# A change to a kernel

A Trainium2 kernel in Tile for eight cores. Each change is traced through the code before it is run; then its result is given, and at the end why.

## The inputs

From the reference program:

~~~python
kernel_name = 'mk_seq_postln_d1_jaxref_r8_5f2724'
_drawn_inputs = setup_float32
def setup_float32(seed: int=0):
    np.random.seed(seed)
    _w = jnp.asarray
    def _L0_attn_setup():
        import jax, jax.numpy as jnp
        import numpy as np
        D_MODEL = 128
        N_HEADS = 16
        HEAD_DIM = D_MODEL // N_HEADS
        key = jax.random.key(0)
        ks = jax.random.split(key, 5)
        x = jax.random.normal(ks[0], (2, 256, D_MODEL), dtype=jnp.float32)
        s_in = 1.0 / np.sqrt(D_MODEL)
        qkv_w = jax.random.uniform(ks[1], (3 * D_MODEL, D_MODEL), jnp.float32, -s_in, s_in)
        qkv_b = jax.random.uniform(ks[2], (3 * D_MODEL,), jnp.float32, -s_in, s_in)
        out_w = jax.random.uniform(ks[3], (D_MODEL, D_MODEL), jnp.float32, -s_in, s_in)
        out_b = jax.random.uniform(ks[4], (D_MODEL,), jnp.float32, -s_in, s_in)
        return {'x': x, 'qkv_w': qkv_w, 'qkv_b': qkv_b, 'out_w': out_w, 'out_b': out_b}
    _L0_attn_in = _L0_attn_setup()
    def _L0_ffn_setup():
        import jax, jax.numpy as jnp
        import numpy as np
        E = 8
        TOPK = 2
        def _moe_forward(x, Wg, W1, W2, W3):
            B, S, D = x.shape
            xt = x.reshape(-1, D)
            T = xt.shape[0]
            logits = xt @ Wg.T
            scores = jax.nn.softmax(logits, axis=-1)
            w, idx = jax.lax.top_k(scores, TOPK)
            w = w / (w.sum(axis=-1, keepdims=True) + 1e-20)
            cw = jnp.zeros((T, E), xt.dtype).at[jnp.arange(T)[:, None], idx].add(w)
            h = jax.nn.silu(jnp.einsum('td,ehd->teh', xt, W1)) * jnp.einsum('td,ehd->teh', xt, W3)
            out = jnp.einsum('teh,edh->ted', h, W2)
            y = jnp.einsum('te,ted->td', cw, out)
            return y.reshape(B, S, D)
        key = jax.random.key(0)
        k0, k1, k2, k3, k4 = jax.random.split(key, 5)
        B, S, D, H = (1, 256, 128, 352)
        scale = 0.02
        x = jax.random.normal(k0, (B, S, D), jnp.float32)
        Wg = jax.random.normal(k1, (E, D), jnp.float32) * scale
        W1 = jax.random.normal(k2, (E, H, D), jnp.float32) * scale
        W2 = jax.random.normal(k3, (E, D, H), jnp.float32) * scale
        W3 = jax.random.normal(k4, (E, H, D), jnp.float32) * scale
        return {'x': x, 'Wg': Wg, 'W1': W1, 'W2': W2, 'W3': W3}
    _L0_ffn_in = _L0_ffn_setup()
    _d = {'L0_attn_x': _L0_attn_in['x'], 'L0_attn_qkv_w': _L0_attn_in['qkv_w'], 'L0_attn_qkv_b': _L0_attn_in['qkv_b'], 'L0_attn_out_w': _L0_attn_in['out_w'], 'L0_attn_out_b': _L0_attn_in['out_b'], 'L0_ffn_Wg': _L0_ffn_in['Wg'], 'L0_ffn_W1': _L0_ffn_in['W1'], 'L0_ffn_W2': _L0_ffn_in['W2'], 'L0_ffn_W3': _L0_ffn_in['W3']}
    _x0 = _d['L0_attn_x']
    _d['L0_attn_x'] = jax.random.normal(jax.random.fold_in(jax.random.key(0), 1), (32, 256, 128), dtype=_x0.dtype)
    del _x0
    return _d
def setup_float32(seed=0):
    import zlib
    import numpy as np
    out = dict(_drawn_inputs(seed))
    spreads = {}
    factors = {'L0_ffn_Wg': 8.0, 'L0_ffn_W1': 8.0, 'L0_ffn_W2': 8.0, 'L0_ffn_W3': 8.0}
    for name, (base, spread) in spreads.items():
        noise = np.random.default_rng([zlib.crc32(name.encode()), seed]).standard_normal(out[name].shape)
        drawn = base * np.exp(spread * noise) if base else spread * noise
        out[name] = jnp.asarray(drawn.astype(out[name].dtype))
    for name, factor in factors.items():
        out[name] = (out[name] * factor).astype(out[name].dtype)
    return out
def setup_inputs():
    return {k: jnp.asarray(v).astype(jnp.bfloat16) for k, v in setup_float32(0).items()}
~~~

## The kernel

This version passes the check below.

~~~python
import numpy as np
import ml_dtypes
import concourse.bass as bass
from concourse import mybir
from contextlib import ExitStack
F32 = mybir.dt.float32
BF = mybir.dt.bfloat16
I32 = mybir.dt.int32
U32 = mybir.dt.uint32
ACT = mybir.ActivationFunctionType
ALU = mybir.AluOpType
AX = mybir.AxisListType
ET = mybir.EngineType
NB = 4
S = 256
T = NB * S
D = 128
H = 16
E = 8
HID = 352
NF = E * HID // 128
SCALE = 1.0 / float(np.sqrt(8.0))
SAFE = 60.0
NS = 5
PATHB = (1, 4, 6, 9)
YLAG = 4
EPS = 1e-5
def input_shard_spec():
    return {"L0_attn_x": (("core_a", "core_b", "hbm"), None, None)}
def _consts():
    p = np.arange(128)
    cf = np.zeros((128, 48), np.float32)
    for j in range(4):
        cf[:, j] = (p % 32) // 8 == j
        cf[:, 4 + j] = ((p % 32) // 8 == (j + 1) % 4) & (p % 8 == 0)
    cf[:, 8] = EPS
    cf[:, 16:32] = (p[:, None] // 8 == np.arange(16)[None, :])
    cf[:, 32:40] = np.arange(8)[None, :]
    cf[:, 40:48] = np.arange(8)[None, :]
    cb = np.zeros((128, 256), np.float32)
    cb[:, :128] = np.eye(128)
    cb[:, 128:] = np.eye(128) - 1.0 / 128
    neg = np.where(p[None, :] > p[:, None], np.float32(-3e38), np.float32(0)).astype(np.float32)
    return cf, cb.astype(ml_dtypes.bfloat16), neg
def kernel(tc, ins, outs):
    nc = tc.nc
    with ExitStack() as es:
        _body(tc, nc, es, ins, outs[0])
def _body(tc, nc, es, ins, out):
    x = ins["L0_attn_x"][:, :, :].flatten_outer_dims()
    cf_np, cb_np, neg_np = _consts()
    cf_d = nc.inline_tensor(cf_np, name="cf_d")
    cb_d = nc.inline_tensor(cb_np, name="cb_d")
    neg_d = nc.inline_tensor(neg_np, name="neg_d")
    sb = es.enter_context(tc.tile_pool(name="sb", bufs=1))
    wk = es.enter_context(tc.tile_pool(name="wk", bufs=2))
    psm = es.enter_context(tc.tile_pool(name="psm", bufs=1, space=bass.MemoryType.PSUM))
    psa_cm = tc.tile_pool(name="psa", bufs=2, space=bass.MemoryType.PSUM)
    psa = psa_cm.__enter__()
    def big():
        return psa.tile([128, 2, 512], F32, name="big", tag="big", bufs=2)
    turn = [0, 0, True]
    def slot(tag, i, shape, dt):
        turn[i] += 1
        if turn[2] and turn[i] % 2 == 0:
            return psa.tile(shape, dt, name=tag + "b", tag=tag + "b", bufs=1)
        return psm.tile(shape, dt, name=tag, tag=tag, bufs=1)
    def misc(shape, dt=F32):
        return slot("misc", 0, shape, dt)
    def acc(shape):
        return slot("acc", 1, shape, F32)
    kept = {}
    def pt(name, b, shape, dt):
        if (name, b) not in kept:
            kept[name, b] = sb.tile(shape, dt, name="%s%d" % (name, b))
        return kept[name, b]
    xT = sb.tile([128, T], BF, name="xT")
    qkvn = sb.tile([128, 3, 128], BF, name="qkvn")
    cb = sb.tile([128, 256], BF, name="cb")
    cf = sb.tile([128, 48], F32, name="cf")
    bqkv = sb.tile([128, 3], BF, name="bqkv")
    wo = sb.tile([128, 128], BF, name="wo")
    wg = sb.tile([8, 128], BF, name="wg")
    bo = sb.tile([128, 1], BF, name="bo")
    w1t = sb.tile([128, E * HID], BF, name="w1t")
    w3t = sb.tile([128, E * HID], BF, name="w3t")
    w2n = sb.tile([128, E, HID], BF, name="w2n")
    w2t = sb.tile([128, NF, 128], BF, name="w2t")
    neg = sb.tile([128, 128], F32, name="neg")
    nc.sync.dma_start_transpose(xT[:, None, :], x)
    nc.scalar.dma_start(out=cb[:], in_=cb_d[:, :])
    nc.scalar.dma_start(out=qkvn[:], in_=ins["L0_attn_qkv_w"][:, :].rearrange("(c p) d -> p c d", p=128))
    nc.gpsimd.dma_start(out=cf[:], in_=cf_d[:, :])
    nc.gpsimd.dma_start(out=bqkv[:], in_=ins["L0_attn_qkv_b"][:].rearrange("(c p) -> p c", p=128))
    nc.sync.dma_start(out=wo[:], in_=ins["L0_attn_out_w"][:, :])
    nc.sync.dma_start(out=wg[:], in_=ins["L0_ffn_Wg"][:, :])
    nc.sync.dma_start(out=bo[:], in_=ins["L0_attn_out_b"][:].rearrange("(p c) -> p c", c=1))
    nc.sync.dma_start_transpose(w1t[:, None, :], ins["L0_ffn_W1"][:, :, :].flatten_outer_dims())
    nc.sync.dma_start_transpose(w3t[:, None, :], ins["L0_ffn_W3"][:, :, :].flatten_outer_dims())
    nc.sync.dma_start(out=w2n[:], in_=ins["L0_ffn_W2"][:, :, :].rearrange("e d h -> d e h"))
    nc.sync.dma_start(out=neg[:], in_=neg_d[:, :])
    nc.sync.dma_start_transpose(w2t[:], w2n[:].rearrange("d e h -> d (e h)"))
    ident = cb[:, 0:128]
    QK = sb.tile([128, NB, 2, S], BF, name="QK")
    Qp = sb.tile([128, 4, T], BF, name="Qp")
    SQ = sb.tile([128, NB, 2, S], BF, name="SQ")
    CG = sb.tile([128, 144], BF, name="CG")
    WO2 = sb.tile([128, 144], BF, name="WO2")
    brow = sb.tile([1, 144], BF, name="brow")
    flag = sb.tile([1, 1], I32, name="flag")
    qkvT = sb.tile([128, 3, 128], BF, name="qkvT")
    warm = sb.tile([1, 8], F32, name="warm")
    dummy = sb.tile([128, 512], BF, name="dummy")
    ones1 = sb.tile([1, 128], BF, name="ones1")
    VV = sb.tile([128, 4 * NB, 8, 18], BF, name="VV")
    mask = sb.tile([128, 64], BF, name="mask")
    nmask = sb.tile([128, 64], BF, name="nmask")
    hsum = sb.tile([128, 32], BF, name="hsum")
    identf = sb.tile([128, 128], F32, name="identf")
    mhalf = sb.tile([128, 2, 1], F32, name="mhalf")
    def setup():
        nc.vector.memset(warm[:], 0.0)
        nc.scalar.activation(warm[:], warm[:], ACT.Exp)
        nc.vector.memset(dummy[:], 0.0)
        nc.vector.memset(ones1[:], 1.0)
        nc.vector.memset(mhalf[:], -0.5)
        nc.gpsimd.memset(mask[:], 3e38)
        nc.gpsimd.memset(nmask[:], 0.0)
        for hf in (slice(0, 64), slice(64, 128)):
            nc.gpsimd.affine_select(out=nmask[hf, :], in_=nmask[hf, :], pattern=[[1, 64]], base=0, channel_multiplier=-1, compare_op=ALU.is_ge, fill=-3e38)
            nc.gpsimd.affine_select(out=mask[hf, :], in_=mask[hf, :], pattern=[[1, 64]], base=0, channel_multiplier=-1, compare_op=ALU.is_ge, fill=0.0)
        nc.vector.memset(VV[:, 0:4], 0.0)
        nc.vector.memset(VV[0:64, 0:4, :, 8:9], 1.0)
        nc.vector.memset(VV[64:128, 0:4, :, 17:18], 1.0)
        nc.gpsimd.memset(VV[:, 4:16], 0.0)
        nc.gpsimd.memset(VV[0:64, 4:16, :, 8:9], 1.0)
        nc.gpsimd.memset(VV[64:128, 4:16, :, 17:18], 1.0)
        wps = big()
        for i in range(7):
            nc.tensor.matmul(wps[:, 0, :], lhsT=dummy[:, 0:128], rhs=dummy[:], start=True, stop=True)
    def setup2():
        nc.gpsimd.memset(hsum[:], 0.0)
        nc.gpsimd.tensor_copy(out=hsum[:, 0:16], in_=cf[:, 16:32])
        nc.gpsimd.tensor_copy(out=identf[:], in_=ident)
    def prep_w():
        pw = misc([128, 3, 128], BF)
        for c in range(3):
            nc.tensor.transpose(pw[:, c, :], qkvn[:, c, :], ident)
        nc.vector.tensor_copy(out=qkvT[:], in_=pw[:])
    held = {}
    def qk_pe(b):
        for w in range(2):
            pq = held["qk", b, w] = misc([128, S])
            nc.tensor.matmul(pq[:], lhsT=qkvT[:, w, :], rhs=xT[:, b * S:b * S + S], start=True, stop=True)
    def qk_cp(b, w, act=False):
        pq = held.pop(("qk", b, w))
        if act:
            nc.scalar.activation(QK[:, b, w, :], pq[:], ACT.Identity, bias=bqkv[:, w:w + 1])
        else:
            nc.vector.tensor_scalar(out=QK[:, b, w, :], in0=pq[:], scalar1=bqkv[:, w:w + 1], scalar2=None, op0=ALU.add)
    def pad(b, js, eng):
        cs = slice(b * S, b * S + S)
        for j in js:
            eng.tensor_scalar(out=Qp[:, j, cs], in0=QK[:, b, 0, :], scalar1=cf[:, j:j + 1], scalar2=None, op0=ALU.mult)
    def prep_v(b):
        pv = misc([128, 4, 64])
        w0 = qkvT[:, 2, :].rearrange("c (p a d) -> c a p d", a=2, d=8)
        w2 = qkvT[:, 2, :].rearrange("c (g a m) -> c a g m", g=2, a=2)
        for k in range(4):
            c0 = b * S + 64 * k
            for a in range(2):
                nc.tensor.matmul(pv[64 * a:64 * a + 64, k, :], lhsT=xT[:, c0:c0 + 64], rhs=w2[:, a] if k == 2 else w0[:, a], start=True, stop=True)
        for a in range(2):
            nc.vector.tensor_copy(out=VV[64 * a:64 * a + 64, 4 * b:4 * b + 4, :, 9 * a:9 * a + 8],
                                  in_=pv[64 * a:64 * a + 64, :, :].rearrange("p k (h d) -> p k h d", d=8))
    wgT = sb.tile([128, 8], BF, name="wgT")
    def small_w():
        nc.vector.tensor_copy(out=CG[:, 0:128], in_=cb[:, 128:256])
        pw = misc([128, 8], BF)
        nc.tensor.transpose(pw[:], wg[:], cb[0:8, 0:8])
        nc.vector.tensor_copy(out=wgT[:], in_=pw[:])
    def small_w1():
        pg = misc([128, 8])
        nc.tensor.matmul(pg[:], lhsT=cb[:, 128:256], rhs=wgT[:], start=True, stop=True)
        nc.vector.tensor_copy(out=CG[:, 128:136], in_=pg[:])
        nc.vector.tensor_tensor(out=CG[:, 136:144], in0=pg[:], in1=CG[:, 128:136], op=ALU.subtract)
    def small_w2():
        pwo = misc([128, 144])
        nc.tensor.matmul(pwo[:], lhsT=wo[:], rhs=CG[:], start=True, stop=True)
        g2 = sb.tile([128, 144], F32, name="g2")
        nc.vector.tensor_copy(out=g2[:], in_=pwo[:])
        nc.vector.tensor_copy(out=WO2[:, 0:128], in_=g2[:, 0:128])
        nc.vector.tensor_tensor(out=g2[:, 128:136], in0=g2[:, 128:136], in1=g2[:, 136:144], op=ALU.add)
        nc.vector.tensor_copy(out=WO2[:, 128:136], in_=g2[:, 128:136])
        nc.vector.tensor_tensor(out=WO2[:, 136:144], in0=g2[:, 128:136], in1=WO2[:, 128:136], op=ALU.subtract)
    def small_w3():
        pb = misc([1, 144])
        nc.tensor.matmul(pb[:], lhsT=bo[:], rhs=CG[:], start=True, stop=False)
        nc.tensor.matmul(pb[:], lhsT=bqkv[:, 2:3], rhs=WO2[:], start=False, stop=True)
        nc.vector.tensor_copy(out=brow[:], in_=pb[:])
    def bound1(b, eng):
        eng.tensor_tensor(out=SQ[:, b], in0=QK[:, b], in1=QK[:, b], op=ALU.mult)
    nmax = sb.tile([128, 1], F32, name="nmax")
    bmax = sb.tile([1, 1], F32, name="bmax")
    def bound2():
        pn = misc([128, 512])
        for b in range(NB):
            nc.tensor.matmul(pn[32 * b:32 * b + 32, :], lhsT=hsum[:], rhs=SQ[:, b].rearrange("p w q -> p (w q)"), start=True, stop=True)
        nc.vector.tensor_reduce(out=nmax[:], in_=pn[:], axis=AX.X, op=ALU.max)
    def bound3():
        pbd = misc([1, 128])
        nc.tensor.matmul(pbd[:], lhsT=nmax[:], rhs=identf[:], start=True, stop=True)
        nc.vector.tensor_reduce(out=bmax[:], in_=pbd[:], axis=AX.X, op=ALU.max)
        nc.vector.tensor_scalar(out=flag[:], in0=bmax[:], scalar1=SAFE / SCALE, scalar2=None, op0=ALU.is_le)
    def g_s(k, Kp=None):
        b, r = k // NS, k % NS
        jj, gg = r // 2, r % 2
        Sp = big()
        def mm(o, g, j, kt, start):
            rg = slice(32 * g, 32 * g + 32)
            k0 = b * S + 64 * kt
            lhsT = QK[rg, b, 1, 64 * kt:64 * kt + 64] if Kp is None else Kp[rg, j, k0:k0 + 64]
            nc.tensor.matmul(o, lhsT=lhsT, rhs=Qp[rg, j, k0:(b + 1) * S], start=start, stop=True, skip_group_check=True)
        if r == 4:
            for j in range(4):
                for g in (0, 1, 2, 3):
                    mm(Sp[64 * (g % 2):64 * (g % 2) + 64, g // 2, 128 * j:128 * j + 128], g, j, 2, True)
        else:
            for pi in range(2):
                v = Sp[:, pi, :].rearrange("p (u q) -> p u q", u=2)[:, :, 0:64]
                nc.tensor.matmul(v, lhsT=ident, rhs=nmask[:, None, :].to_broadcast([128, 2, 64]), start=True, stop=False, skip_group_check=True)
                nc.tensor.matmul(Sp[:, pi, 448:512], lhsT=ident, rhs=nmask[:], start=False, stop=False, skip_group_check=True)
            for kt, c0 in ((0, 0), (1, 256), (3, 448)):
                for a in range(2):
                    for pi in range(2):
                        mm(Sp[64 * a:64 * a + 64, pi, c0:c0 + S - 64 * kt], 2 * gg + pi, 2 * jj + a, kt, False)
        return Sp
    Ps, Os = {}, {}
    def g_exp(k, Sp):
        P = Ps[k] = wk.tile([128, 2, 512], BF, name="P", tag="P", bufs=4)
        nc.scalar.activation(P[:].rearrange("p i q -> p (i q)"), Sp[:].rearrange("p i q -> p (i q)"), ACT.Exp, scale=SCALE)
    def g_mask(k):
        P = Ps[k]
        if k % NS == 4:
            v = P[:].rearrange("p i (j q) -> p (i j) q", j=4)[:, :, 0:64]
            nc.vector.tensor_tensor(out=v, in0=v, in1=mask[:, None, :].to_broadcast([128, 8, 64]), op=ALU.min)
    def g_av(k):
        b, r = k // NS, k % NS
        jj, gg = r // 2, r % 2
        if r == 0:
            Os[b] = acc([128, 2, 8, 18])
        O, P = Os[b], Ps[k]
        def mm(o, l, v, start=False, stop=False):
            nc.tensor.matmul(o, lhsT=l, rhs=v, start=start, stop=stop, skip_group_check=True)
        if r == 4:
            Oh = O[:, 1].rearrange("p h (a v) -> p (h a) v", a=2)
            for be in range(2):
                for j in range(4):
                    h0 = 8 * be + j
                    mm(Oh[:, h0:h0 + 5:4, :], P[:, be, 128 * j:128 * j + 128], VV[:, 4 * b + 2, 4 * be + j, :], stop=(be == 1 and j == 3))
        else:
            for pi in range(2):
                p = 2 * (2 * gg + pi) + jj
                v = [VV[:, 4 * b + kt, p, :] for kt in range(4)]
                mm(O[:, 0, p, :], P[:, pi, 0:128], v[0], start=(r == 0 and pi == 0))
                mm(O[64:128, 0, p, :], P[:, pi, 256:320], v[1])
                mm(O[:, 1, p, :], P[:, pi, 128:256], v[0])
                mm(O[:, 1, p, :], P[:, pi, 320:448], v[1])
                mm(O[64:128, 1, p, :], P[:, pi, 448:512], v[3])
    onact = set()
    def copy(b, out, in_):
        if b in onact:
            nc.scalar.copy(out=out, in_=in_)
        else:
            nc.vector.tensor_copy(out=out, in_=in_)
    def f_norm(b):
        Ov = Os[b][:].rearrange("p t h (a v) -> p t (h a) v", a=2)
        rec = wk.tile([128, 2, H, 1], F32, name="rec")
        nc.vector.reciprocal(out=rec[:], in_=Ov[:, :, :, 8:9])
        On = pt("On", b, [128, 2, 128], BF)
        nc.vector.tensor_tensor(out=On[:].rearrange("p t (h d) -> p t h d", d=8), in0=Ov[:, :, :, 0:8],
                                in1=rec[:].to_broadcast([128, 2, H, 8]), op=ALU.mult)
    def f_ot(b):
        ps = held["ot", b] = misc([128, 2, 128], BF)
        On = pt("On", b, [128, 2, 128], BF)
        for t in range(2):
            nc.tensor.transpose(ps[:, t, :], On[:, t, :], ident)
    def f_otcp(b):
        copy(b, pt("OT", b, [128, 2, 128], BF)[:], held.pop(("ot", b))[:])
    def f_r(b):
        OT = pt("OT", b, [128, 2, 128], BF)
        R = held["r", b] = misc([128, 2, 144])
        for t in range(2):
            q0 = b * S + t * 128
            nc.tensor.matmul(R[:, t, :], lhsT=OT[:, t, :], rhs=WO2[:], start=True, stop=False)
            nc.tensor.matmul(R[:, t, :], lhsT=xT[:, q0:q0 + 128], rhs=CG[:], start=False, stop=False)
            nc.tensor.matmul(R[:, t, :], lhsT=ones1[:], rhs=brow[:], start=False, stop=True)
    def f_rcp(b):
        copy(b, pt("RS", b, [128, 2, 144], F32)[:], held.pop(("r", b))[:])
    def ln_stats(srcs, mv, rstd):
        st = wk.tile([128, 2, 6], F32, name="st")
        for t in range(2):
            nc.vector.bn_stats(out=st[:, t, :], in_=srcs[t])
        for t in range(2):
            nc.vector.bn_aggr(out=mv[:, t, :], in_=st[:, t, :])
        ve = wk.tile([128, 2, 1], F32, name="ve")
        nc.vector.tensor_scalar(out=ve[:], in0=mv[:, :, 1:2], scalar1=EPS, scalar2=None, op0=ALU.add)
        nc.gpsimd.tensor_tensor(out=rstd[:], in0=ve[:], in1=mhalf[:], op=ALU.pow)
    def f_ln(b):
        RS = pt("RS", b, [128, 2, 144], F32)
        mv, rstd = pt("mv", b, [128, 2, 2], F32), pt("rstd", b, [128, 2, 1], F32)
        ln_stats([RS[:, t, 0:128] for t in range(2)], mv, rstd)
    def f_x1(b):
        RS = pt("RS", b, [128, 2, 144], F32)
        mv, rstd = pt("mv", b, [128, 2, 2], F32), pt("rstd", b, [128, 2, 1], F32)
        x1 = pt("x1", b, [128, 2, 128], BF)
        for t in range(2):
            nc.vector.tensor_scalar(out=x1[:, t, :], in0=RS[:, t, 0:128], scalar1=mv[:, t, 0:1], scalar2=rstd[:, t, :], op0=ALU.subtract, op1=ALU.mult)
    def f_x1t(b):
        px = held["x1t", b] = misc([128, 2, 128], BF)
        for t in range(2):
            nc.tensor.transpose(px[:, t, :], pt("x1", b, [128, 2, 128], BF)[:, t, :], ident)
    def f_x1tcp(b):
        copy(b, pt("x1T", b, [128, 256], BF)[:], held.pop(("x1t", b))[:].rearrange("p t q -> p (t q)"))
    def f_gate(b):
        RS, rstd = pt("RS", b, [128, 2, 144], F32), pt("rstd", b, [128, 2, 1], F32)
        L = pt("L", b, [128, 2, 8], F32)
        nc.vector.tensor_tensor(out=L[:], in0=RS[:, :, 128:136], in1=RS[:, :, 136:144], op=ALU.add)
        m8 = wk.tile([128, 2, 8], F32, name="m8")
        for t in range(2):
            nc.vector.max(out=m8[:, t, :], in_=L[:, t, :])
        top = pt("top", b, [128, 2, 8], F32)
        rest = wk.tile([128, 2, 8], F32, name="rest")
        mk = pt("mk", b, [128, 2, 8], F32)
        nc.vector.memset(top[:], 3e38)
        nc.vector.tensor_copy(out=top[:, :, 0:2], in_=m8[:, :, 0:2])
        for t in range(2):
            nc.vector.match_replace(out=rest[:, t, :], in_to_replace=top[:, t, :], in_values=L[:, t, :], imm_value=-3e38)
        nc.vector.tensor_tensor(out=mk[:], in0=rest[:], in1=L[:], op=ALU.not_equal)
        nc.vector.tensor_tensor(out=L[:], in0=L[:], in1=m8[:, :, 0:1].to_broadcast([128, 2, 8]), op=ALU.subtract)
        nc.vector.tensor_tensor(out=L[:], in0=L[:], in1=rstd[:].to_broadcast([128, 2, 8]), op=ALU.mult)
    def f_ex(b):
        ex = pt("ex", b, [128, 2, 8], F32)
        nc.scalar.activation(ex[:], pt("L", b, [128, 2, 8], F32)[:], ACT.Exp if b < 2 else ACT.Tanh, scale=1.0 if b < 2 else 0.5)
    def f_cw(b):
        mk, ex = pt("mk", b, [128, 2, 8], F32), pt("ex", b, [128, 2, 8], F32)
        if b >= 2:
            den = wk.tile([128, 2, 8], F32, name="den")
            nc.vector.tensor_scalar(out=den[:], in0=ex[:], scalar1=-1.0, scalar2=1.0, op0=ALU.mult, op1=ALU.add)
            nc.vector.reciprocal(out=den[:], in_=den[:])
            nc.vector.scalar_tensor_tensor(out=ex[:], in0=ex[:], scalar=1.0, in1=den[:], op0=ALU.add, op1=ALU.mult)
        sm = wk.tile([128, 2, 1], F32, name="sm")
        s2 = wk.tile([128, 2, 1], F32, name="s2")
        exm = wk.tile([128, 2, 8], F32, name="exm")
        nc.vector.tensor_tensor(out=exm[:], in0=ex[:], in1=mk[:], op=ALU.mult)
        nc.vector.tensor_reduce(out=sm[:], in_=ex[:], axis=AX.X, op=ALU.add)
        nc.vector.tensor_reduce(out=s2[:], in_=exm[:], axis=AX.X, op=ALU.add)
        nc.vector.scalar_tensor_tensor(out=s2[:], in0=sm[:], scalar=1e-20, in1=s2[:], op0=ALU.mult, op1=ALU.add)
        nc.vector.reciprocal(out=s2[:], in_=s2[:])
        nc.vector.tensor_tensor(out=pt("cw", b, [128, 2, 8], BF)[:], in0=exm[:], in1=s2[:].to_broadcast([128, 2, 8]), op=ALU.mult)
    cwds = [nc.dram_tensor("cwd%d" % b, [16, 128], BF) for b in range(NB)]
    def f_cwt(b):
        pc = misc([16, 128], BF)
        nc.tensor.transpose(pc[:], pt("cw", b, [128, 2, 8], BF)[:].rearrange("p t e -> p (t e)"), ident)
        cwT = pt("cwT", b, [16, 128], BF)
        nc.vector.tensor_copy(out=cwT[:], in_=pc[:])
        nc.sync.dma_start(out=cwds[b][:, :], in_=cwT[:])
        CW = pt("CW", b, [128, 2, 8, 128], BF)
        nc.sync.dma_start(out=CW[:], in_=cwds[b][:, :].rearrange("(o t e) q -> o t e q", o=1, t=2).to_broadcast([128, 2, 8, 128]))
    def f_xe(b, e0, ne, eng):
        xe, CW, x1T = pt("xe", b, [128, 2, 8, 128], BF), pt("CW", b, [128, 2, 8, 128], BF), pt("x1T", b, [128, 256], BF)
        for t in range(2):
            eng.tensor_tensor(out=xe[:, t, e0:e0 + ne], in0=CW[:, t, e0:e0 + ne], in1=x1T[:, None, 128 * t:128 * t + 128].to_broadcast([128, ne, 128]), op=ALU.mult)
    hTs, Ys = {}, {}
    def m_h(n, hh):
        b, u = n // 11, n % 11
        x1T, xe = kept["x1T", b], kept["xe", b]
        HH = hh.tile([128, 2, 512], F32, name="HH", tag="HH", bufs=3)
        for s in range(2):
            f0 = (2 * u + s) * 128
            nc.tensor.matmul(HH[:, 0, s * 256:s * 256 + 256], lhsT=w1t[:, f0:f0 + 128], rhs=x1T[:], start=True, stop=True)
        for s in range(2):
            f0 = (2 * u + s) * 128
            for lo, w in _pieces(f0):
                e = (f0 + lo) // HID
                nc.tensor.matmul(HH[lo:lo + w, 1, s * 256:s * 256 + 256], lhsT=w3t[:, f0 + lo:f0 + lo + w], rhs=xe[:, :, e, :], start=True, stop=True)
        sl = wk.tile([128, 512], BF, name="sl", tag="sl", bufs=4)
        nc.scalar.activation(sl[:], HH[:, 0, :], ACT.Silu)
        hT = hTs[n] = wk.tile([128, 2, 256], BF, name="hT", tag="hT", bufs=10)
        h = hT[:].rearrange("p s q -> p (s q)")
        if u in PATHB and n < 11 * NB - 2:
            h3 = wk.tile([128, 512], BF, name="h3", tag="h3", bufs=3)
            nc.scalar.copy(out=h3[:], in_=HH[:, 1, :])
            nc.gpsimd.tensor_tensor(out=h, in0=h3[:], in1=sl[:], op=ALU.mult)
        else:
            nc.vector.tensor_tensor(out=h, in0=HH[:, 1, :], in1=sl[:], op=ALU.mult)
    def m_y(n):
        b, u = n // 11, n % 11
        if u == 0:
            Ys[b] = acc([128, 2, 128])
            for t in range(2):
                nc.tensor.matmul(Ys[b][:, t, :], lhsT=kept["x1T", b][:, t::2], rhs=ident, start=(t == 0), stop=False, skip_group_check=True)
        for s in range(2):
            k = 2 * u + s
            for t in range(2):
                nc.tensor.matmul(Ys[b][:, t, :], lhsT=hTs[n][:, s, t::2], rhs=w2t[:, k, :], start=False, stop=(k == NF - 1 and t == 1), skip_group_check=True)
    everys = [sb.tile([128, 8, 256], BF, name="every%d" % b) for b in range(NB)]
    def fin(b):
        Y = Ys[b]
        mv, rstd = pt("mv2", b, [128, 2, 2], F32), pt("rstd2", b, [128, 2, 1], F32)
        ln_stats([Y[:, t, :] for t in range(2)], mv, rstd)
    def fin2(b, cc):
        Y = Ys[b]
        mv, rstd = pt("mv2", b, [128, 2, 2], F32), pt("rstd2", b, [128, 2, 1], F32)
        y = wk.tile([128, 2, 128], BF, name="y", tag="y", bufs=4)
        for t in range(2):
            nc.vector.tensor_scalar(out=y[:, t, :], in0=Y[:, t, :], scalar1=mv[:, t, 0:1], scalar2=rstd[:, t, :], op0=ALU.subtract, op1=ALU.mult)
        cc.remote_dma_broadcast_einops(everys[b][:], y[:].rearrange("p t d -> p (t d)"), remote_sem=cc.sems[b], repeat="R p f -> S p R f")
        cc.wait_inc(cc.sems[b], 16, acquire=[everys[b][:]])
    def store(b):
        nc.sync.dma_start(out=out[:, :, :].rearrange("(r b) (p t) d -> b p r (t d)", b=NB, t=2)[b], in_=everys[b][:])
    tasks = {}
    replay = []
    NG = NS * NB
    MS = NG + 2
    def due(step, f, *a, redo=False):
        tasks.setdefault(step, []).append((f, a))
        if redo:
            replay.append((f, a))
    due(0, setup2)
    due(0, prep_v, 0)
    due(0, qk_pe, 1)
    due(1, qk_cp, 1, 0)
    due(1, qk_cp, 1, 1)
    due(1, pad, 1, range(4), nc.gpsimd)
    due(1, bound1, 0, nc.gpsimd)
    due(2, small_w)
    due(3, small_w1)
    due(3, prep_v, 1)
    due(4, qk_pe, 2)
    due(4, qk_cp, 2, 0)
    due(4, pad, 2, range(4), nc.gpsimd)
    due(5, qk_cp, 2, 1)
    due(5, small_w2)
    due(5, bound1, 1, nc.gpsimd)
    due(6, small_w3)
    due(7, f_norm, 0)
    due(7, prep_v, 2)
    due(8, f_ot, 0, redo=True)
    due(8, f_otcp, 0, redo=True)
    due(8, bound1, 2, nc.gpsimd)
    due(9, f_r, 0, redo=True)
    due(9, f_rcp, 0, redo=True)
    due(9, f_ln, 0, redo=True)
    due(9, qk_pe, 3)
    due(9, qk_cp, 3, 0)
    due(9, qk_cp, 3, 1)
    due(9, pad, 3, range(4), nc.gpsimd)
    due(10, f_x1, 0, redo=True)
    due(10, f_gate, 0, redo=True)
    due(11, f_ex, 0, redo=True)
    due(11, f_x1t, 0, redo=True)
    due(11, f_x1tcp, 0, redo=True)
    due(12, f_norm, 1)
    due(12, f_cw, 0, redo=True)
    due(13, f_cwt, 0, redo=True)
    due(13, bound1, 3, nc.gpsimd)
    due(14, prep_v, 3)
    due(15, f_ot, 1, redo=True)
    due(15, f_otcp, 1, redo=True)
    due(16, bound2)
    due(17, f_norm, 2)
    due(17, f_r, 1, redo=True)
    due(17, f_rcp, 1, redo=True)
    due(17, f_ln, 1, redo=True)
    due(18, bound3)
    due(19, f_x1, 1, redo=True)
    due(19, f_gate, 1, redo=True)
    due(20, f_ex, 1, redo=True)
    due(20, f_x1t, 1, redo=True)
    due(20, f_x1tcp, 1, redo=True)
    due(21, f_xe, 0, 0, 4, nc.vector, redo=True)
    due(21, f_xe, 0, 4, 4, nc.vector, redo=True)
    due(22, f_norm, 3)
    m0 = MS + 1
    due(m0, f_cw, 1)
    due(m0 + 1, f_cwt, 1)
    for e in range(8):
        due(m0 + 6 + e // 2, f_xe, 1, e, 1, nc.vector if e % 4 == 3 else nc.gpsimd)
    for b in range(2, NB):
        s0 = m0 + 9 * (b - 2)
        due(s0, f_ot, b)
        due(s0 + 1, f_otcp, b)
        due(s0 + 2, f_r, b)
        due(s0 + 3, f_rcp, b)
        due(s0 + 4, f_ln, b)
        due(s0 + 6, f_x1, b)
        due(s0 + 6, f_gate, b)
        due(s0 + 7, f_ex, b)
        due(s0 + 7, f_x1t, b)
        due(s0 + 8, f_x1tcp, b)
        due(s0 + 9, f_cw, b)
        due(s0 + 10, f_cwt, b)
        for e in range(8):
            due(s0 + 15 + e // 2, f_xe, b, e, 1, nc.vector if e % 2 else nc.gpsimd)
    def run(step):
        for f, a in tasks.pop(step, []):
            f(*a)
    with tc.manual_schedule(engines={ET.PE, ET.Activation, ET.Pool, ET.DVE, ET.SP}):
        setup()
        prep_w()
        qk_pe(0)
        qk_cp(0, 1, act=True)
        qk_cp(0, 0)
        pad(0, (0, 1, 2, 3), nc.vector)
        for k in range(NG + 2):
            if k < NG:
                g_exp(k, g_s(k))
            if 1 <= k <= NG:
                g_mask(k - 1)
            if k >= 2:
                g_av(k - 2)
            run(k)
        run(MS)
        rv = nc.values_load(flag[:], engines=[ET.PE, ET.DVE, ET.Pool, ET.Activation, ET.SP], min_val=0, max_val=1,
                            skip_runtime_bounds_check_because="the flag is the result of a comparison, 0 or 1")
        with tc.If(rv < 1):
            with tc.tile_pool(name="tm", bufs=2) as tm:
                Kp = tm.tile([128, 4, T], BF, name="Kp", bufs=1)
                for j in range(4):
                    for b in range(NB):
                        nc.vector.tensor_scalar(out=Kp[:, j, b * S:b * S + S], in0=QK[:, b, 1, :], scalar1=cf[:, j:j + 1], scalar2=cf[:, 4 + j:5 + j], op0=ALU.mult, op1=ALU.add)
                _true_max(nc, tm, big, misc, Qp, Kp, neg, ident)
                for k in range(NG):
                    g_exp(k, g_s(k, Kp))
                    g_mask(k)
                    g_av(k)
                    if k % NS == NS - 1:
                        f_norm(k // NS)
                for f, a in replay:
                    f(*a)
        psa_cm.__exit__(None, None, None)
        turn[2] = False
        onact.update((1, 2, 3))
        hh = es.enter_context(tc.tile_pool(name="psh", bufs=3, space=bass.MemoryType.PSUM, reuse_waits="tile"))
        ydone, hold = 0, 0
        nsteps = 11 * NB
        with tc.collective(replica_groups=[list(range(8))], shared_outs=[e[:] for e in everys], sems=NB) as cc:
            n = 0
            while ydone < nsteps or tasks:
                if n < nsteps:
                    m_h(n, hh)
                for i in range(2):
                    if n < hold:
                        break
                    if ydone < nsteps and (ydone <= n - YLAG or n >= nsteps):
                        m_y(ydone)
                        ydone += 1
                        if ydone % 11 == 0:
                            b = ydone // 11 - 1
                            fin(b)
                            if b == NB - 1:
                                fin2(b, cc)
                                store(b)
                            else:
                                due(m0 + n + 2, fin2, b, cc)
                                due(m0 + n + 8, store, b)
                            hold = n + 3
                run(m0 + n)
                n += 1
    assert not tasks
def _pieces(f0):
    cut = -f0 % HID
    if cut == 0 or cut >= 128:
        return [(0, 128)]
    if cut == 32:
        return [(0, 32), (32, 32), (64, 64)]
    if cut == 64:
        return [(0, 64), (64, 64)]
    return [(0, 64), (64, 32), (96, 32)]
def _true_max(nc, tm, big, misc, Qp, Kp, neg, ident):
    for b in range(NB):
        for t in range(2):
            q0 = b * S + t * 128
            n = 128 * (t + 1)
            mp = tm.tile([128, 4, 128], BF, name="mp")
            nc.vector.memset(mp[:], 0.0)
            for j in range(4):
                for gg in range(2):
                    Sp = big()
                    for i in range(2):
                        rg = slice(32 * (gg * 2 + i), 32 * (gg * 2 + i) + 32)
                        nc.tensor.matmul(Sp[:, i, 0:n], lhsT=Qp[rg, j, q0:q0 + 128], rhs=Kp[rg, j, b * S:b * S + n], start=True, stop=True)
                    ms = tm.tile([128, 2, 256], F32, name="ms")
                    if t:
                        nc.vector.tensor_copy(out=ms[:, :, 0:128], in_=Sp[:, :, 0:128])
                    nc.vector.tensor_tensor(out=ms[:, :, n - 128:n], in0=Sp[:, :, n - 128:n], in1=neg[:, None, :].to_broadcast([128, 2, 128]), op=ALU.add)
                    mx = tm.tile([128, 2, 1], F32, name="mx")
                    nc.vector.tensor_reduce(out=mx[:], in_=ms[:, :, 0:n], axis=AX.X, op=ALU.max)
                    for i in range(2):
                        r = 32 * (gg * 2 + i) + 8 * ((j + 1) % 4)
                        nc.vector.tensor_scalar(out=mp[:, j, r:r + 1], in0=mx[:, i, :], scalar1=-1.0, scalar2=None, op0=ALU.mult)
            for j in range(4):
                pm = misc([128, 128])
                nc.tensor.matmul(pm[:], lhsT=mp[:, j, :], rhs=ident, start=True, stop=True)
                nc.vector.tensor_tensor(out=Qp[:, j, q0:q0 + 128], in0=pm[:], in1=Qp[:, j, q0:q0 + 128], op=ALU.add)
~~~

## The check

Each version is built for the chip and then run in the instruction-level simulator with its race detector on. The run must end, and the outputs must be finite and agree with the reference within bounds. A version can fail by a data race, a semaphore race, a deadlock, NaN or inf, wrong values, a read of memory that it has not written, or a refusal by the build. The simulator fills memory that was never written with NaN and refuses most reads of bytes that still belong to an earlier tile. Tile gives a tile its slot at its first write; tiles of one tag take their slots in the order in which the code first writes them, while other ready work may be reordered; a deadlock over slots is found when the kernel is built.

## Change 1, to the kernel above

~~~diff
--- before.py
+++ after.py
@@ -135,9 +135,11 @@
         nc.gpsimd.memset(VV[:, 4:16], 0.0)
         nc.gpsimd.memset(VV[0:64, 4:16, :, 8:9], 1.0)
         nc.gpsimd.memset(VV[64:128, 4:16, :, 17:18], 1.0)
-        wps = big()
-        for i in range(7):
-            nc.tensor.matmul(wps[:, 0, :], lhsT=dummy[:, 0:128], rhs=dummy[:], start=True, stop=True)
+        fill(8)
+    def fill(n):
+        wps = misc([128, 512])
+        for i in range(n):
+            nc.tensor.matmul(wps[:], lhsT=dummy[:, 0:128], rhs=dummy[:], start=True, stop=True)
     def setup2():
         nc.gpsimd.memset(hsum[:], 0.0)
         nc.gpsimd.tensor_copy(out=hsum[:, 0:16], in_=cf[:, 16:32])
@@ -259,14 +261,14 @@
                     h0 = 8 * be + j
                     mm(Oh[:, h0:h0 + 5:4, :], P[:, be, 128 * j:128 * j + 128], VV[:, 4 * b + 2, 4 * be + j, :], stop=(be == 1 and j == 3))
         else:
+            full, half = [], []
             for pi in range(2):
                 p = 2 * (2 * gg + pi) + jj
                 v = [VV[:, 4 * b + kt, p, :] for kt in range(4)]
-                mm(O[:, 0, p, :], P[:, pi, 0:128], v[0], start=(r == 0 and pi == 0))
-                mm(O[64:128, 0, p, :], P[:, pi, 256:320], v[1])
-                mm(O[:, 1, p, :], P[:, pi, 128:256], v[0])
-                mm(O[:, 1, p, :], P[:, pi, 320:448], v[1])
-                mm(O[64:128, 1, p, :], P[:, pi, 448:512], v[3])
+                full += [(O[:, 0, p, :], P[:, pi, 0:128], v[0]), (O[:, 1, p, :], P[:, pi, 128:256], v[0]), (O[:, 1, p, :], P[:, pi, 320:448], v[1])]
+                half += [(O[64:128, 0, p, :], P[:, pi, 256:320], v[1]), (O[64:128, 1, p, :], P[:, pi, 448:512], v[3])]
+            for i, m in enumerate(full + half if r == 0 else half + full):
+                mm(*m, start=(r == 0 and i == 0))
     onact = set()
     def copy(b, out, in_):
         if b in onact:
@@ -432,14 +434,17 @@
     due(0, qk_pe, 1)
     due(1, qk_cp, 1, 0)
     due(1, qk_cp, 1, 1)
-    due(1, pad, 1, range(4), nc.gpsimd)
+    due(1, pad, 1, (0, 1), nc.vector)
     due(1, bound1, 0, nc.gpsimd)
     due(2, small_w)
+    due(2, pad, 1, (2, 3), nc.gpsimd)
+    due(5, pad, 2, (2, 3), nc.gpsimd)
+    due(10, pad, 3, (2, 3), nc.gpsimd)
     due(3, small_w1)
     due(3, prep_v, 1)
     due(4, qk_pe, 2)
     due(4, qk_cp, 2, 0)
-    due(4, pad, 2, range(4), nc.gpsimd)
+    due(4, pad, 2, (0, 1), nc.vector)
     due(5, qk_cp, 2, 1)
     due(5, small_w2)
     due(5, bound1, 1, nc.gpsimd)
@@ -455,7 +460,7 @@
     due(9, qk_pe, 3)
     due(9, qk_cp, 3, 0)
     due(9, qk_cp, 3, 1)
-    due(9, pad, 3, range(4), nc.gpsimd)
+    due(9, pad, 3, (0, 1), nc.vector)
     due(10, f_x1, 0, redo=True)
     due(10, f_gate, 0, redo=True)
     due(11, f_ex, 0, redo=True)
@@ -509,10 +514,12 @@
     with tc.manual_schedule(engines={ET.PE, ET.Activation, ET.Pool, ET.DVE, ET.SP}):
         setup()
         prep_w()
+        fill(2)
         qk_pe(0)
         qk_cp(0, 1, act=True)
         qk_cp(0, 0)
         pad(0, (0, 1, 2, 3), nc.vector)
+        fill(4)
         for k in range(NG + 2):
             if k < NG:
                 g_exp(k, g_s(k))
~~~

### Trace

1. Hunks in the diff's order.
 - `setup`: the `big()` warm-up tile and its 7 matmuls go. `fill(n)` takes one `misc([128, 512])` tile and issues n matmuls on `dummy`; `setup` calls `fill(8)`. Touches tags `big`, `misc`, `miscb` and the counter `turn[0]`.
 - `g_av`: for r 0 to 3 the ten PV matmuls are collected into `full` (M=128) and `half` (M=64, partitions 64:128). r=0 issues full then half, other r issue half then full; `start` only at r=0, i=0. Touches the `O` bank.
 - Schedule: `pad` of batches 1, 2, 3 splits into j=(0,1) on vector at steps 1, 4, 9 and j=(2,3) on gpsimd at steps 2, 5, 10.
 - Main: `fill(2)` after `prep_w()`, `fill(4)` after `pad(0, ...)`.

2. Names and operands of `fill`. It is defined after `setup` in `_body`, but `setup()` is called much later, so the closure is bound. `dummy` gets `nc.vector.memset(dummy[:], 0.0)` earlier in `setup`, so all 128x512 bf16 elements are written before any fill reads them. Output [128, 512] F32 is 2048 bytes per partition, exactly one bank, and lhsT is 128 columns. Nobody reads the tile, and every matmul has `start=True`. Repeated writes come from TensorE alone, and the Trainium skill's PSUM page says matmuls complete in program order, so the overwrites are ordered.

3. PSUM space. `big` 2 x 2 banks, `misc`, `acc`, `miscb`, `accb` one each: 8 banks. A full-bank misc tile already exists in `bound2`, and a slot is padded to a bank anyway. The total stays 8.

4. Does the shifted alternation make a misc tile wait for a reader that comes later? Three extra allocations flip the parity. Numbering now: fill(8) is 1 (`misc`), `prep_w` 2 (`miscb`), fill(2) 3 (`misc`), `qk_pe(0)` 4 and 5, fill(4) 6, `prep_v(0)` 7, `qk_pe(1)` 8 and 9. Allocation i needs tile i-2 consumed.
 - Tile 4 needs tile 2 free: `qkvT` is copied in `prep_w`, earlier on DVE.
 - Tile 5 needs tile 3, written only by earlier PE work.
 - Tile 6 needs tile 4, read by `qk_cp(0, 0)` on DVE, placed before `fill(4)`. That copy waits on tile 4's matmul and `bqkv`, nothing later on PE.
 - Tile 7 needs tile 5, read by the ScalarE copy `qk_cp(0, 1, act=True)`, also earlier.
 - Tiles 8 and 9 need 6 and 7; `prep_v` copies 7 inside itself.

5. Middle and last trips. Tile 10 (`small_w`, step 2) needs 8, whose `qk_cp` is at step 1. `small_w1` is 11, `prep_v(1)` 12, `qk_pe(2)` 13 and 14. Tile 14 is read by `qk_cp(2, 1)` in step 5; between them only `pad` runs, which allocates nothing, and `small_w2` (15) follows. 16 is `small_w3`, 17 `prep_v(2)`, 18 `f_ot(0)`, 19 `f_r(0)`, 20 and 21 `qk_pe(3)`, copied in the same step. The last before the If is `f_x1t(1)`, number 29, copied by `f_x1tcp` in step 20. `held` is empty at the If. So every wait points backwards in the code's order, and no slot cycle appears.

6. Parity beyond the If. Inside it, 32 misc tiles in `_true_max` and 7 in the replay use both tags under either parity, and each is consumed there. After `psa_cm.__exit__` and `turn[2] = False` only `psm` serves misc. `turn[1]` is not touched by `fill`, so `Os` and `Ys` keep their banks. The removed `wps` shifts the `big` rotation by one; each `Sp` from `g_s` is read by `g_exp` in the same trip, before the slot returns two trips later.

7. `g_av` at r=0. jj=0, gg=0, so p=0 and 2. i=0 is `O[:, 0, 0, :]` from `P[:, 0, 0:128]`, `start=True`, M=128: the PSUM page says this clears the bits of the bank in all four quadrants. `O` is 2x8x18 F32 = 1152 bytes, one bank. The other full matmuls overwrite clear columns; the second `O[:, 1, p, :]` adds to the first. The halves follow and add on partitions 64:128. All ten terms are kept: lhsT slices 0:128, 128:256, 320:448, 256:320, 448:512 pair with v[0], v[0], v[1], v[1], v[3] as before.

8. `g_av` at r=1 (p=4, 6), r=2 (p=1, 3), r=3 (p=5, 7): halves first. Question: does the later full matmul erase or miscount the half? `O[64:128, 0, 4, :]` with `start=False` meets bits cleared at r=0, since no earlier r touches columns of p=4, so quadrants 2 and 3 are overwritten and their bits set. Then `O[:, 0, 4, :]` finds bits clear in quadrants 0 and 1, where it overwrites, and set in 2 and 3, where it adds. Per the PSUM page the bit belongs to a quadrant and column, and 64 is a quadrant boundary, so no inactive partitions get a false bit. On O[:, 1, p]: v[3]'s half overwrites 64:128, the first full overwrites 0:64 and adds above, the second adds everywhere. Sums are equal up to order.

9. The mixed partition state in one matmul is new; `g_s` already mixes set and clear columns (cols 0:64 set by the mask, 64:256 clear). `skip_group_check=True` remains in `mm`. r=4 follows with all columns set, because r 0 to 3 covered every p in both t, so `Oh` adds. Its `stop=True` is still last, and PE order puts r=0's clearing matmul first. In the replay the same sequence runs on fresh `acc` tiles.

10. Pad: who writes each Qp slice before the read? Batch 1 is first read at k=5 (j 0,1), its pads are at steps 1 and 2. Batch 2 is read at k=10, pads at 4 and 5; batch 3 at k=15, pads at 9 and 10. All j are covered once. Each reads `QK[:, b, 0, :]`, written by `qk_cp(b, 0)` at steps 1, 4, 9, listed before the pad there. At step 5 the gpsimd pad is listed ahead of `qk_cp(2, 1)`, but that copy writes w=1, which `pad` does not read. At step 10 it precedes `f_x1` and has no shared tile.

11. Engine rules for the pads. DVE `tensor_scalar` has one SBUF tensor plus a `cf` pointer scalar, both from partition 0, so the two-quadrant hang has no instance. The gpsimd pads touch SBUF only. DVE and Pool write disjoint j slices, and Tile orders their reads by PE.

12. Weighing. No hunk leaves an unwritten byte, a forward wait or an illegal operand. The riskiest new access is the full matmul over a bank half already written in partitions 64:128; it is closed by `start=(r == 0 and i == 0)` with the first issue at r=0 being a 128-partition one. The residual risk is how the simulator treats bits that differ by partition. The forecast is a pass.

Verdict before the run: it passes the check (chance of passing: 90 in 100).

### Result

The version passed the check.

## Why change 1 passed

A near version read memory that it had not written, or went out of bounds:

~~~text
concourse.bass_interp.WorkerFailure: Worker process crashed during simulation: 1 (exit code 1), 2 (exit code 1), 3 (exit code 1), 4 (exit code 1), 5 (exit code 1), 6 (exit code 1), 7 (exit code 1), 8 (exit code 1)
Worker 1 raised RuntimeError: Attempt to read data for sbuf tensor QK_132 (id: 19) accessed memory that's uninitialized
(The other workers' errors are in this exception's `raised`, and on stderr.)
~~~

From that version to this one:

~~~diff
--- before.py
+++ after.py
@@ -438,7 +438,7 @@
     due(1, bound1, 0, nc.gpsimd)
     due(2, small_w)
-    due(1, pad, 1, (2, 3), nc.gpsimd)
-    due(4, pad, 2, (2, 3), nc.gpsimd)
-    due(9, pad, 3, (2, 3), nc.gpsimd)
+    due(2, pad, 1, (2, 3), nc.gpsimd)
+    due(5, pad, 2, (2, 3), nc.gpsimd)
+    due(10, pad, 3, (2, 3), nc.gpsimd)
     due(3, small_w1)
     due(3, prep_v, 1)
~~~

The split of `pad` is where the near version broke. `due` appends to a per-step list with `tasks.setdefault(step, []).append((f, a))`, and `run` executes that list in the order of registration. The lines for j=(2,3) are registered ahead of `due(4, qk_cp, 2, 0)` and `due(9, qk_cp, 3, 0)`.

In the near version, `due(4, pad, 2, (2, 3), nc.gpsimd)` therefore ran first in step 4 and read `QK[:, 2, 0, :]` before `qk_cp` had written it. Step 9 had the same fault for batch 3. Batch 1 was safe there, because `due(1, qk_cp, 1, 0)` is registered earlier. The message names `QK_132` as uninitialized but not the batch; batch 2, being first, is likely.

Here `due(5, pad, 2, (2, 3), nc.gpsimd)` and `due(10, pad, 3, (2, 3), nc.gpsimd)` fall one step after those copies. They are still ahead of the first reads of `Qp` for those batches, at k=10 and k=15. Batch 1 is padded at steps 1 and 2, read from k=5. The rule, that an instruction traced before the writer has no value to wait for, comes from the code's list order and the message.

The trace in hindsight. Step 10 decided it: it set each `qk_cp(b, 0)` before the pads and saw that step 5's pad comes ahead of `qk_cp(2, 1)`, which writes w=1.

Step 5 is false in "between them only `pad` runs": `qk_cp(2, 0)` and trip k=5's `g_s`, `g_exp`, `g_mask` and `g_av` also run there. None allocates a misc tile, so its conclusion stands. Step 9 is loose in "In the replay the same sequence runs": the list `replay` holds no `g_av`, which the If arm calls from its own loop before the replay; the `acc` tiles there are fresh all the same. The numbering up to 29, the 32 and 7 misc tiles, and the 1152 bytes recount correctly.

Step 12 ranked the PV reorder as riskiest, while the near run failed on the pads. The pass settles the doubt about bits differing by partition for the simulator only; a chip was not run.

To carry over. When a deferred task is split or moved in a list run in registration order, check its place against the writer of its input within the same step, for every batch, and not only the step number.
